# A change to a kernel

A Trainium2 kernel in raw Bass for eight cores. Each change is traced through the code before it is run; then its result is given, and at the end why.

## The inputs

The reference program's inputs, by name, type and shape, before any split over the cores:

~~~text
x: float32 [2, 256, 512]
ctx_2048: float32 [2, 4096, 512]
mask_1xSxS2_ff0: float32 [1, 256, 4096]
L0_xattn_Wq: float32 [512, 2048]
L0_xattn_bq: float32 [2048]
L0_xattn_Wk: float32 [512, 512]
L0_xattn_bk: float32 [512]
L0_xattn_Wv: float32 [512, 512]
L0_xattn_bv: float32 [512]
L0_xattn_Wo: float32 [2048, 512]
L0_xattn_qn_w: float32 [128]
L0_xattn_kn_w: float32 [128]
L0_attn_wq: float32 [512, 512]
L0_attn_wk: float32 [512, 512]
L0_attn_wv: float32 [512, 512]
L0_attn_wo: float32 [512, 512]
L0_attn_lambda_q1: float32 [16]
L0_attn_lambda_k1: float32 [16]
L0_attn_lambda_q2: float32 [16]
L0_attn_lambda_k2: float32 [16]
L0_attn_subln_w: float32 [32]
L0_ffn_w_gate_up: float32 [4096, 512]
L0_ffn_w_proj: float32 [512, 2048]
~~~

## The kernel

This version passes the check below. Parts that the changes do not touch are left out, as marked.

~~~python
from contextlib import ExitStack
import concourse.bass as bass
from concourse import mybir
F32 = mybir.dt.float32
F32R = mybir.dt.float32r
BF16 = mybir.dt.bfloat16
ALU = mybir.AluOpType
ACT = mybir.ActivationFunctionType
AX = mybir.AxisListType
P = 128
BANK = 512
B, S, D = 2, 256, 512
SE = 4096
NH, NKV, HD = 16, 4, 128
GROUP = NH // NKV
DC = D // P
QT = S // P
CORES = 8
SHARE = CORES // B
ROWS = S // SHARE
LN_EPS = 1e-5
PARTS = 4
ER = SE // PARTS
ET = ER // P
ECH = ER // BANK
UNITS = NKV * QT
USC = ECH * GROUP
SCORES = UNITS * USC
STEPS = UNITS * ET
LEAD = USC + GROUP + 2
HUGE = 3.0e38
DH, DE = 16, 32
DHEADS = D // DE
HC = P // DE
LAMBDA_INIT = 0.8 - 0.6 * 2.718281828459045 ** (-0.3 * 12)
H = 4 * D
QG = 64
NG = D // QG
GU_PIECES = 2 * H // P
PIECES = GU_PIECES + DC * (H // BANK)
FT = H // P
FFN_EPS = 2.0 ** -23
class Memory:
    def __init__(self, nc, ctx, tag):
        self.nc, self.ctx, self.tag = nc, ctx, tag
        self.sems = []
        ctx.callback(self.clear)
    def clear(self):
        if self.sems:
            self.nc.clear_and_free_semaphores(self.sems)
            self.nc.all_engine_barrier()
    def sb(self, name, shape, dt=F32):
        return self.ctx.enter_context(self.nc.sbuf_tensor(f"{self.tag}_{name}", shape, dt))
    def ps(self, name, shape=(P, BANK), dt=F32):
        return self.ctx.enter_context(self.nc.psum_tensor(f"{self.tag}_{name}", list(shape), dt))
    def sem(self, name):
        self.sems.append(self.nc.alloc_semaphore(f"{self.tag}_{name}"))
        return self.sems[-1]
def f32(ap):
    return ap.bitcast(F32)
def cross_order():
    order = []
    ternary_lag = {"Qa": 2, "Qb": 6, "Qc": 7, "Qd": 8, "Qe": 11, "Qf": 13}
    def ternary(step):
        for what, lag in ternary_lag.items():
            i, early = divmod(step - lag, 4)
            if early == 0 and 0 <= i < PIECES:
                order.append((what, 0, i))
    early = {47: "C0", 48: "C1", 49: "C2", 50: "K0", 52: "K1", 54: "X0 K2", 56: "V0 C3 X1", 57: "K3", 58: "V1 C4 X2",
             60: "V2 C5 X3", 61: "K4"}
    first = ("C0 M0 C1 K0 M1 K1 C2 V0 X0 L0 V1 X1 N0 K2 w0 D0 V2 C3 G0 X2 w1 G1 w2 K3 G2 Y0 C4 G3 Y1 w3 G4 Y2 G5 Y3 "
# ... lines 72 to 75 left out
    def add(part, text):
        for word in text.split():
            order.append((word[0], part, int(word[1:])))
    exponentials = (0, 1, 3, 4)
    for part in range(PARTS):
        last = part == PARTS - 1
# ... lines 82 to 123 left out
def cross_attention_stage(nc, ident, ident16, neghalf, headeps, ones, p, mask_sb, o, tw, ins, q_dram, ternary_dram,
                          dw, dw_in, diff_inputs):
    d_kT, d_v, d_qm, fold, subs = diff_inputs
    x_dram, context, mask, Wq, bq, Wkv, bk, bv, Wo, ffn_w = (
        ins[n] for n in ("x", "context", "mask", "Wq", "bq", "Wkv", "bk", "bv", "Wo", "ffn_w"))
    order = cross_order()
    with ExitStack() as ctx:
# ... lines 131 to 157 left out
        def take(*shape):
            n = shape[0] * (shape[1] if len(shape) > 1 else 1)
            taken[0] += n
            a = tw[:, taken[0] - n:taken[0]]
            return a if len(shape) == 1 else a.rearrange("p (a b) -> p a b", b=shape[1])
        lam, prod, dots, lexp, ldiff, factor, sub, half1, half, fold1, d_stats, d_mv, d_veps, d_rstd = (
            take(*shape) for shape in ((4, DH), (2, DH), (2,), (2,), (1,), (1,), (1,), (2 * HC,), (2 * HC,), (ROWS,),
                                       (QT, 6), (QT, 2), (QT,), (QT,)))
# ... lines 166 to 188 left out
        part_sum = m.sb("part_sum", [P, 2, GROUP])
        diff = m.sb("diff", [P, 2, GROUP])
        alpha = m.sb("alpha", [P, 2, GROUP])
        tw16 = m.sb("tw16", [P, 3, BANK], BF16)
        tsign = m.sb("tsign", [P, BANK], BF16)
        tabs = m.sb("tabs", [P, NG])
        tscale = m.sb("tscale", [P, 2, NG], BF16)
        tlimit = m.sb("tlimit", [P, NG])
        tbig = m.sb("tbig", [P, BANK], BF16)
        that = m.sb("that", [P, BANK], BF16)
        tr = m.sb("tr", [P, BANK], BF16)
        trT = m.sb("trT", [P, 2, BANK], BF16)
        ps_s = [m.ps(f"ps_s{i}") for i in range(2)]
        ps_pT = [m.ps(f"ps_pT{i}") for i in range(2)]
        ps_oT = m.ps("ps_oT")
        ps_k = m.ps("ps_k")
        ps_v = m.ps("ps_v")
        ps_turn = m.ps("ps_turn")
# ... lines 207 to 271 left out
        init_done = m.sem("init_done")
# ... lines 273 to 299 left out
        d_v_ps = m.sem("d_v_ps")
        dve_waited = m.sem("dve_waited")
        tw_in = m.sem("tw_in")
        tw16_done = m.sem("tw16_done")
        tsign_done = m.sem("tsign_done")
        tabsolute_done = m.sem("tabsolute_done")
        tabs_done = m.sem("tabs_done")
        tscale_done = m.sem("tscale_done")
        tlimit_done = m.sem("tlimit_done")
        tbig_done = m.sem("tbig_done")
        tmag_done = m.sem("tmag_done")
        that_done = m.sem("that_done")
        tdelta_done = m.sem("tdelta_done")
        tr_done = m.sem("tr_done")
        trT_ps = m.sem("trT_ps")
        trT_done = m.sem("trT_done")
        t_stored = [m.sem(f"t_stored{i}") for i in range(2)]
        block = ctx.enter_context(nc.Block())
        def heads(a):
            return a.rearrange("p (h d) -> p h d", d=HD)
        def over_heads(a):
            return a.unsqueeze(2).to_broadcast([P, GROUP, HD])
        def grouped(a):
            return a.rearrange("p (g k) -> p g k", k=QG)
        def over_group(a):
            return a.unsqueeze(2).to_broadcast([P, NG, QG])
        @block.sync
        def _(sp):
            def load_context(tile):
                if tile < PARTS * ET:
                    if tile >= 2:
                        sp.wait_ge(cT_lo_done, tile - 1)
                    sp.dma_start(c_in[:, tile % 2, :], context[tile].rearrange("p c n -> p (c n)"))\
                      .then_inc(ctx_in[tile % 2], 16)
            def load_queries(n):
                if n < PARTS * UNITS:
                    sp.wait_ge(s_ps, (n - 1) * USC)
                    if n < 4:
                        sp.wait_ge(q_stored[n % 2], UNITS // 2 * 16)
                    sp.dma_start(f32(q[:, n % 2]), q_dram[n % UNITS].rearrange("a p n -> p a n"))\
                      .then_inc(q_in[n % 2], 16)
            def load_mask(part):
                if part >= 1:
                    sp.wait_ge(scored, part * SCORES)
                else:
                    sp.wait_ge(qb_done, UNITS)
                for t in range(QT):
                    sp.dma_start(mask_sb[:, t, :], mask[t * P:(t + 1) * P, part * ER:(part + 1) * ER])\
                      .then_inc(mask_in, 16)
            def load_ternary(k):
                if k < PIECES:
                    if k >= 1:
                        sp.wait_ge(tw16_done, k)
                    sp.dma_start(tw[:, :], ffn_w[k]).then_inc(tw_in, 16)
            def load_output_weights(pair):
                sp.wait_ge(cT_lo_done, PARTS * ET)
                sp.wait_ge(w_lo_done, 2 * DC + 2 * pair)
                sp.dma_start(wo_raw[:, :, :], Wo[pair]).then_inc(wo_in, 16)
# ... lines 358 to 367 left out
            def load_query_bias(g):
                cols = slice(g * BANK, (g + 1) * BANK)
                sp.dma_start(bq_sb[:, cols], bq[cols].partition_broadcast(P)).then_inc(bq_in, 16)
# ... lines 371 to 385 left out
            for what, part, i in order:
# ... lines 387 to 395 left out
                elif what == "S" and i % USC == USC - 1:
# ... lines 397 to 399 left out
                    if i == SCORES - 1 and part == PARTS - 1:
                        sp.wait_ge(scored, PARTS * SCORES)
                        sp.dma_start(dw[0], ins["dweights"][0]).then_inc(dw_in[0], 16)
                        sp.wait_ge(tr_done, PIECES)
                        for k in range(4):
                            sp.dma_start(lam[:, k, :], ins["lambdas"][k].partition_broadcast(P))\
                              .then_inc(d_small_in, 16)
                        sp.dma_start(sub, ins["subln_w"]).then_inc(d_small_in, 16)
                elif what == "X" and part * ET + i == PARTS * ET - 1:
                    load_output_weights(0)
                elif what == "Qa":
                    load_ternary(i + 1)
                elif what == "Qf":
                    sp.wait_ge(trT_done, i + 1)
                    sp.dma_start(ternary_dram[i], trT[:, i % 2, :]).then_inc(t_stored[i % 2], 16)
                elif what == "P" and i % 2 == 1 and i + 1 < NH:
                    load_output_weights((i + 1) // 2)
                elif what == "O" and i == 2 * QT - 1:
# ... lines 418 to 420 left out
                elif what == "T" and part == PARTS - 1 and i == STEPS - ET - 1:
                    sp.wait_ge(pT_ps, PARTS * STEPS - ET)
                    for k in (1, 2):
                        sp.dma_start(dw[k], ins["dweights"][k]).then_inc(dw_in[k], 16)
            for i in range(2):
                sp.wait_ge(t_stored[i], PIECES // 2 * 16)
        @block.tensor
        def _(pe):
            turn_free = []
            v_free = []
            def wait_free(free, sem, count):
                for waited in free:
                    pe.wait_ge(*waited)
                free[:] = [(sem, count)]
            def keep_busy(n):
                for _ in range(n):
                    nc.tensor.matmul(ps_oT[:, 0:P], ident16[:, :], ident16[:, :], start=True, stop=True)
            def project(tile, ps, slot, done):
                pe.wait_ge(cT_lo_done, tile + 1)
                n = 0
                for c in range(DC):
                    if tile == 0:
                        if slot == 0 and c >= 1:
                            keep_busy(14)
                        pe.wait_ge(w_lo_done, slot * DC + c + 1)
                    for a, w in ((cT_hi, w_hi), (cT_hi, w_lo), (cT_lo, w_hi)):
                        last = nc.tensor.matmul(ps[:, :], a[:, tile % 3, c, :], w[slot][:, c, :],
# ... lines 448 to 450 left out
            for what, part, i in order:
# ... lines 452 to 544 left out
                elif what == "J":
                    unit = part * UNITS + i
                    pe.wait_ge(oT_done, unit + 1)
                    wait_free(turn_free, oN_done, unit + 1)
                    for r in range(GROUP):
                        last = nc.tensor.transpose(ps_turn[:, r * P:(r + 1) * P], oT[:, r * P:(r + 1) * P],
                                                   ident[:, :])
                    last.then_inc(oN_ps, 1)
                elif what == "Qf":
                    pe.wait_ge(tr_done, i + 1)
                    wait_free(v_free, trT_done, i + 1)
                    for c in range(DC):
                        last = nc.tensor.transpose(ps_v[:, :].bitcast(BF16)[:, c * P:(c + 1) * P],
                                                   tr[:, c * P:(c + 1) * P], ident16[:, :])
                    last.then_inc(trT_ps, 1)
                elif what == "O":
                    pe.wait_ge(joined, part * UNITS + i + 1)
                    wait_free(turn_free, oF_lo_done, i + 1)
                    for r in range(GROUP):
                        last = nc.tensor.transpose(ps_turn[:, r * P:(r + 1) * P], o[:, i, r * HD:(r + 1) * HD],
                                                   ident[:, :])
                    last.then_inc(oF_ps, 1)
                elif what == "Z":
# ... lines 568 to 570 left out
                    if i < QT:
                        pe.wait_ge(ssq_done, PARTS * ET)
                        for waited in v_free:
                            pe.wait_ge(*waited)
                    for r in range(GROUP):
# ... lines 576 to 580 left out
                elif what == "b":
                    pe.wait_ge(scored, PARTS * SCORES)
                    for _ in range(i):
                        nc.tensor.matmul(ps_s[1][:, 0:P], ident16[:, :], ident16[:, :], start=True, stop=True)
                elif what == "h":
                    pe.wait_ge(d_xn_done, i + 1)
                    pe.wait_ge(scored, PARTS * SCORES)
                    if i >= 1:
                        pe.wait_ge(d_xT_done, i)
# ... lines 590 to 623 left out
        def _(act):
            def split(slot):
                for c in range(DC):
                    act.wait_ge(w_in[slot][c], 16)
                    nc.scalar.copy(w_hi[slot][:, c, :], w_raw[slot][:, c, :]).then_inc(w_hi_done, 1)
            for what, part, i in order:
# ... lines 630 to 689 left out
                elif what == "B":
# ... lines 691 to 694 left out
                    nc.scalar.activation(alpha[:, unit % 2, :], diff[:, unit % 2, :], ACT.Exp).then_inc(alpha_done, 1)
                    nc.scalar.copy(max_old[:, i, :], max_new[:, i, :]).then_inc(max_kept, 1)
                elif what == "H":
                    n = part * STEPS + i
                    act.wait_ge(pT_ps, n + 1)
                    if n >= 2:
                        act.wait_ge(pv_done, n - 1)
                    nc.scalar.copy(pT_hi[:, n % 2, :], ps_pT[n % 2][:, :]).then_inc(pT_hi_done, 1)
                elif what == "U":
                    unit = part * UNITS + i
                    act.wait_ge(pv_done, (unit + 1) * ET)
                    if unit >= 1:
                        act.wait_ge(oN_ps, unit)
                    nc.scalar.copy(oT[:, :], ps_oT[:, :]).then_inc(oT_done, 1)
                elif what == "J" and part < PARTS - 1:
                    unit = part * UNITS + i
                    act.wait_ge(oN_ps, unit + 1)
                    if unit >= 1:
                        act.wait_ge(joined, unit)
                    nc.scalar.copy(oN[:, :], ps_turn[:, :]).then_inc(oN_done, 1)
                elif what == "Qb":
                    act.wait_ge(tw16_done, i + 1)
                    if i >= 1:
                        act.wait_ge(that_done, i)
                    nc.scalar.activation(tbig[:, :], tw16[:, i % 3, :], ACT.Abs).then_inc(tabsolute_done, 1)
                    nc.scalar.activation(tsign[:, :], tw16[:, i % 3, :], ACT.Sign).then_inc(tsign_done, 1)
                elif what == "Qf":
                    act.wait_ge(trT_ps, i + 1)
                    if i >= 2:
                        act.wait_ge(t_stored[i % 2], i // 2 * 16)
                    nc.scalar.copy(trT[:, i % 2, :], ps_v[:, :].bitcast(BF16)[:, 0:BANK]).then_inc(trT_done, 1)
                elif what == "P":
                    g, r = i // GROUP, i % GROUP
                    if g >= 2:
                        act.wait_ge(y_ps, (g - 1) * QT)
                    else:
                        act.wait_ge(v_ps, PARTS * ET)
                    act.wait_ge(wo_in, (i // 2 + 1) * 16)
                    nc.scalar.copy(w_hi[g % 2][:, r, :], wo_raw[:, i % 2, :]).then_inc(w_hi_done, 1)
                elif what == "O":
                    act.wait_ge(oF_ps, i + 1)
# ... lines 736 to 756 left out
        def _(dve):
            def split(slot):
                for c in range(DC):
                    dve.wait_ge(w_hi_done, slot * DC + c + 1)
                    nc.vector.tensor_tensor(w_lo[slot][:, c, :], w_raw[slot][:, c, :], f32(w_hi[slot][:, c, :]),
                                            ALU.subtract).then_inc(w_lo_done, 1)
            for what, part, i in order:
# ... lines 764 to 843 left out
                elif what == "S":
# ... lines 845 to 847 left out
                    if i == 0:
                        dve.wait_ge(mask_in, (part + 1) * QT * 16)
                        dve.wait_ge(init_done, 3)
                        dve.wait_ge(wq_lo_done, NKV * DC)
                        if part >= 1:
# ... lines 853 to 871 left out
                elif what == "H":
                    n = part * STEPS + i
                    dve.wait_ge(pT_hi_done, n + 1)
                    nc.vector.tensor_tensor(pT_lo[:, n % 2, :], ps_pT[n % 2][:, :], f32(pT_hi[:, n % 2, :]),
                                            ALU.subtract).then_inc(pT_lo_done, 1)
                elif what == "Qb":
                    slot = i % 2
                    dve.wait_ge(tw16_done, i + 1)
                    nc.vector.tensor_reduce(tabs[:, :], grouped(tw16[:, i % 3, :]), AX.X, ALU.add,
                                            apply_absolute_value=True).then_inc(tabs_done, 1)
                    dve.wait_ge(tabs_done, i + 1)
                    if i >= 1:
                        dve.wait_ge(tmag_done, i)
                    nc.vector.tensor_scalar(tscale[:, slot, :], tabs[:, :], 1.0 / QG, 1e-8, ALU.mult, ALU.max)\
                      .then_inc(tscale_done, 1)
                    dve.wait_ge(tscale_done, i + 1)
                    nc.vector.tensor_scalar(tlimit[:, :], tscale[:, slot, :], 257.0 / 512.0, None, ALU.mult)\
                      .then_inc(tlimit_done, 1)
                elif what == "Qc":
                    dve.wait_ge(tlimit_done, i + 1)
                    dve.wait_ge(tabsolute_done, i + 1)
                    nc.vector.tensor_tensor(grouped(tbig[:, :]), grouped(tbig[:, :]), over_group(tlimit[:, :]),
                                            ALU.is_gt).then_inc(tbig_done, 1)
                elif what == "Qe":
                    dve.wait_ge(tdelta_done, i + 1)
                    if i >= 1:
                        dve.wait_ge(trT_ps, i)
                    nc.vector.tensor_tensor(tr[:, :], tw16[:, i % 3, :], that[:, :], ALU.add).then_inc(tr_done, 1)
                elif what == "P":
                    slot, r = i // GROUP % 2, i % GROUP
                    dve.wait_ge(w_hi_done, 2 * DC + i + 1)
                    nc.vector.tensor_tensor(w_lo[slot][:, r, :], wo_raw[:, i % 2, :], f32(w_hi[slot][:, r, :]),
                                            ALU.subtract).then_inc(w_lo_done, 1)
                elif what == "U" and part == PARTS - 1:
                    dve.wait_ge(total_done, part * UNITS + i + 1)
                    nc.vector.reciprocal(rtotal[:, i, :], total[:, i, :]).then_inc(rtotal_done, 1)
                elif what == "J" and part == PARTS - 1:
# ... lines 909 to 912 left out
                    nc.vector.tensor_tensor(heads(oN[:, :]), heads(ps_turn[:, :]), over_heads(rtotal[:, i, :]),
                                            ALU.mult).then_inc(oN_done, 1)
                    dve.wait_ge(oN_done, unit + 1)
                    dve.wait_ge(o_scaled, unit + 1)
                    nc.vector.tensor_tensor(o[:, i, :], o[:, i, :], oN[:, :], ALU.add).then_inc(joined, 1)
                elif what == "O":
# ... lines 919 to 921 left out
                    nc.vector.scalar_tensor_tensor(oF_lo[:, :], ps_turn[:, :], bv_sb[:, i // QT:i // QT + 1],
                                                   f32(oF_hi[:, :]), ALU.add, ALU.subtract).then_inc(oF_lo_done, 1)
                elif what == "c":
                    dve.wait_ge(scored, PARTS * SCORES)
                    dve.wait_ge(tw16_done, PIECES)
                    nc.vector.tensor_reduce(half1, ident[:, :].rearrange("p (j c) -> p j c", c=DH), AX.X, ALU.add)\
                      .then_inc(d_setup, 1)
                    dve.wait_ge(d_setup, 1)
                    nc.vector.tensor_scalar(half, half1, float(DH) ** -0.5, None, ALU.mult).then_inc(d_setup, 1)
                    nc.vector.tensor_tensor(fold1, ident[:, 0:ROWS], ident[:, ROWS:2 * ROWS], ALU.add)\
                      .then_inc(d_setup, 1)
                    dve.wait_ge(d_small_in, 80)
                    nc.vector.tensor_tensor(prod, lam[:, 0:4:2, :], lam[:, 1:4:2, :], ALU.mult).then_inc(d_setup, 1)
                    dve.wait_ge(d_setup, 4)
                    nc.vector.reduce_sum(dots, prod, axis=AX.X).then_inc(d_setup, 1)
                    dve.wait_ge(lexp_done, 1)
                    nc.vector.tensor_tensor(ldiff, lexp[:, 1:2], lexp[:, 0:1], ALU.subtract).then_inc(d_setup, 1)
                    nc.vector.memset(factor[0:ROWS, :], 1.0).then_inc(d_setup, 1)
                    dve.wait_ge(d_setup, 7)
                    nc.vector.tensor_scalar(factor[ROWS:P, :], ldiff[ROWS:P, :], -LAMBDA_INIT, None, ALU.add)\
                      .then_inc(d_setup, 1)
                    dve.wait_ge(d_setup, 8)
                    nc.vector.tensor_scalar(fold, fold1, factor[:, 0:1], None, ALU.mult).then_inc(d_setup, 1)
                    nc.vector.tensor_scalar(subs, sub, 1.0 - LAMBDA_INIT, None, ALU.mult).then_inc(d_setup, 1)
                elif what == "n":
                    dve.wait_ge(y_ps, UNITS - QT + i + 1)
# ... lines 948 to 955 left out
                    nc.vector.tensor_scalar(d_xn[:, i, :], o[:, i, :], d_mv[:, i, 0:1], d_rstd[:, i:i + 1],
                                            ALU.subtract, ALU.mult).then_inc(d_xn_done, 1)
                elif what == "m":
                    dve.wait_ge(d_q_ps, i + 1)
                    dve.wait_ge(pT_ps, PARTS * STEPS)
                    for j in range(2):
                        nc.vector.tensor_tensor(d_qm[:, 2 * i + j], d_ps_q[i][:, j * ROWS:(j + 1) * ROWS].unsqueeze(1)
# ... lines 963 to 966 left out
        def _(pool):
            nc.gpsimd.memset(neghalf[:, :], -0.5).then_inc(ready, 1)
            nc.gpsimd.memset(headeps[:, :], HD * 1e-6).then_inc(ready, 1)
            nc.gpsimd.memset(ones[:, :], 1.0).then_inc(ready, 1)
            nc.gpsimd.memset(ident[:, :], 0.0).then_inc(cleared, 1)
            nc.gpsimd.memset(ident16[:, :], 0.0).then_inc(cleared, 1)
            pool.wait_ge(cleared, 2)
            for a in (ident, ident16):
                nc.gpsimd.affine_select(out=a[:, :], in_=a[:, :], compare_op=ALU.not_equal, fill=1.0, base=0,
                                        pattern=[[-1, P]], channel_multiplier=1).then_inc(ready, 1)
            nc.gpsimd.memset(total[:, :, :], 0.0).then_inc(init_done, 1)
            nc.gpsimd.memset(max_old[:, :, :], HUGE).then_inc(init_done, 1)
            pool.wait_ge(ready, 5)
            pool.wait_ge(init_done, 2)
            for what, part, i in order:
                if what == "L":
# ... lines 983 to 989 left out
                elif what == "G":
# ... lines 991 to 996 left out
                    nc.gpsimd.tensor_tensor(heads(qn[:, slot, :]), heads(qb[:, slot, :]), over_heads(qrs[:, :]),
                                            ALU.mult).then_inc(qn_done, 1)
                elif what == "I":
                    pool.wait_ge(qT_ps, UNITS)
                    nc.gpsimd.memset(o[:, :, :], 0.0).then_inc(init_done, 1)
                    pool.wait_ge(init_done, 3)
                elif what == "K":
                    tile = part * ET + i
# ... lines 1005 to 1031 left out
                elif what == "J" and part < PARTS - 1:
                    unit = part * UNITS + i
                    pool.wait_ge(alpha_done, unit + 1)
                    nc.gpsimd.tensor_tensor(heads(o[:, i, :]), heads(o[:, i, :]), over_heads(alpha[:, unit % 2, :]),
                                            ALU.mult).then_inc(o_scaled, 1)
                    pool.wait_ge(o_scaled, unit + 1)
                    pool.wait_ge(oN_done, unit + 1)
                    nc.gpsimd.tensor_tensor(o[:, i, :], o[:, i, :], oN[:, :], ALU.add).then_inc(joined, 1)
                elif what == "Qa":
                    pool.wait_ge(tw_in, (i + 1) * 16)
                    if i >= 3:
                        pool.wait_ge(tr_done, i - 2)
                    nc.gpsimd.tensor_copy(tw16[:, i % 3, :], tw[:, :]).then_inc(tw16_done, 1)
                elif what == "n":
                    pool.wait_ge(d_mv_done, i + 1)
                    nc.gpsimd.tensor_scalar(d_veps[:, i:i + 1], d_mv[:, i, 1:2], LN_EPS, None, ALU.add)\
                      .then_inc(d_veps_done, 1)
                    pool.wait_ge(d_veps_done, i + 1)
                    nc.gpsimd.tensor_tensor(d_rstd[:, i:i + 1], d_veps[:, i:i + 1], neghalf[:, 0:1], ALU.pow)\
                      .then_inc(d_rstd_done, 1)
                elif what == "Qd":
                    slot = i % 2
                    pool.wait_ge(tbig_done, i + 1)
                    if i >= 1:
                        pool.wait_ge(tr_done, i)
                    nc.gpsimd.tensor_tensor(grouped(that[:, :]), grouped(tbig[:, :]),
                                            over_group(tscale[:, slot, :]), ALU.mult).then_inc(tmag_done, 1)
                    pool.wait_ge(tmag_done, i + 1)
                    pool.wait_ge(tsign_done, i + 1)
                    nc.gpsimd.tensor_tensor(that[:, :], that[:, :], tsign[:, :], ALU.mult).then_inc(that_done, 1)
                    pool.wait_ge(that_done, i + 1)
                    nc.gpsimd.tensor_tensor(that[:, :], that[:, :], tw16[:, i % 3, :], ALU.subtract)\
                      .then_inc(tdelta_done, 1)
def tail_stage(nc, ident, ident16, neghalf, ones, x1, spare, diff_inputs, dw_o_dram, dw_o_in, ternary_dram, out, stored):
    kT, v, qm, fold, subs = diff_inputs
    with ExitStack() as ctx:
# ... lines 1068 to 1091 left out
        NB = 4
        HB = FT * ROWS // NB
# ... lines 1094 to 1145 left out
        PAIRS = DHEADS // 2
# ... lines 1147 to 1157 left out
        UT = HB // ROWS
        @block.sync
        def _(sp):
            sp.dma_start(dw_o[:, :, :], dw_o_dram).then_inc(dw_o_in, 16)
            for i in range(4):
                n = GU_PIECES // 4
                sp.dma_start(gu[:, i * n:(i + 1) * n].rearrange("p k c n -> p k (c n)"),
                             ternary_dram[i * n:(i + 1) * n].rearrange("k p n -> p k n")).then_inc(gu_in, 16)
            sp.dma_start(pr[:, :].rearrange("p k c n -> p k (c n)"),
                         ternary_dram[GU_PIECES:PIECES].rearrange("k p n -> p k n")).then_inc(pr_in, 16)
            sp.wait_ge(res_done, 1)
            sp.dma_start(out, res[:, :]).then_inc(stored, 16)
            sp.wait_ge(stored, 16)
        @block.vector
        def _(dve):
            def negated_max(n):
                dve.wait_ge(s_ps, n + 1)
                nc.vector.tensor_reduce(nmax[:, 2 * n:2 * n + 2], ps_s[n % 3][:, :].rearrange("p (h s) -> p h s", h=2),
                                        AX.X, ALU.max, negate=True).then_inc(nmax_done, 1)
            def turning(n):
                dve.wait_ge(exp_done, n + 1)
                nc.vector.reciprocal(rsum[:, 2 * n:2 * n + 2], sums[:, 2 * n:2 * n + 2]).then_inc(rsum_done, 1)
                dve.wait_ge(rsum_done, n + 1)
                nc.vector.tensor_tensor(turn[:, 2 * n:2 * n + 2, :], fold[:, :].unsqueeze(1)
                                        .to_broadcast([P, 2, ROWS]), rsum[:, 2 * n:2 * n + 2].unsqueeze(2)
                                        .to_broadcast([P, 2, ROWS]), ALU.mult).then_inc(turn_done, 1)
            def per_head(a):
                return a.rearrange("p (h e) -> p h e", e=DE)
            def head_norm(i):
                half_heads = slice(i * DHEADS // 2, (i + 1) * DHEADS // 2)
                cols = slice(i * D // 2, (i + 1) * D // 2)
                dve.wait_ge(sq_done, i + 1)
                nc.vector.reduce_sum(ssq[:, half_heads], per_head(sq[:, cols]), axis=AX.X).then_inc(ssq_done, 1)
                dve.wait_ge(ssq_done, i + 1)
                nc.vector.tensor_scalar(var[:, half_heads], ssq[:, half_heads], 1.0 / DE, 1e-5, ALU.mult, ALU.add)\
                  .then_inc(var_done, 1)
# ... lines 1194 to 1225 left out
            def sigmoid(n):
                dve.wait_ge(en_done, n + 1)
                nc.vector.tensor_scalar(en1[:, n, :], en[:, n, :], 1.0, None, ALU.add).then_inc(en1_done, 1)
                dve.wait_ge(en1_done, n + 1)
                nc.vector.reciprocal(sig[:, n, :], en1[:, n, :]).then_inc(sig_done, 1)
                dve.wait_ge(sig_done, n + 1)
                nc.vector.tensor_tensor(gs[:, n, :], ps_g[n], sig[:, n, :], ALU.mult).then_inc(gs_done, 1)
            def hidden(n):
                dve.wait_ge(gs_done, n + 1)
                dve.wait_ge(u_ps, n + 1)
                nc.vector.tensor_tensor(h[:, n, :], ps_u[n], gs[:, n, :], ALU.mult).then_inc(h_done, 1)
# ... lines 1237 to 1250 left out
        def _(pool):
            for i in range(2):
                half_heads = slice(i * DHEADS // 2, (i + 1) * DHEADS // 2)
                pool.wait_ge(var_done, i + 1)
                nc.gpsimd.tensor_tensor(rs[:, half_heads], var[:, half_heads], neghalf[0:ROWS, half_heads], ALU.pow)\
                  .then_inc(rs_done, 1)
            pool.wait_ge(mv_done, 1)
            nc.gpsimd.tensor_scalar(veps[:, :], mv[:, 1:2], LN_EPS, None, ALU.add).then_inc(veps_done, 1)
            pool.wait_ge(veps_done, 1)
            nc.gpsimd.tensor_tensor(rstd[:, :], veps[:, :], neghalf[0:ROWS, 0:1], ALU.pow).then_inc(rstd_done, 1)
            for n in range(NB):
                pool.wait_ge(hb_done[0], n + 1)
                nc.gpsimd.tensor_tensor(hr[:, n, :], h[:, n, :], hb[0][:, n, :], ALU.subtract).then_inc(hr_done, 1)
                pool.wait_ge(hb_done[1], n + 1)
                nc.gpsimd.tensor_tensor(hb[2][:, n, :], hr[:, n, :], hb[1][:, n, :], ALU.subtract)\
                  .then_inc(hb_done[2], 1)
            pool.wait_ge(fvar_done, 1)
            nc.gpsimd.tensor_tensor(finv[:, :], fvar[:, :], neghalf[0:ROWS, 0:1], ALU.pow).then_inc(finv_done, 1)
        @block.scalar
        def _(act):
            def exponentials(n):
                act.wait_ge(nmax_done, n + 1)
                for j in range(2):
                    i = 2 * n + j
                    last = nc.scalar.activation(e[:, i, :], ps_s[n % 3][:, j * S:(j + 1) * S], ACT.Exp,
                                                bias=nmax[:, i:i + 1], accum_out=sums[:, i:i + 1])
                last.then_inc(exp_done, 1)
            def unload(n):
                act.wait_ge(cT_ps, n + 1)
                nc.scalar.copy(cT[:, 2 * n:2 * n + 2].rearrange("p h t n -> p (h t n)"),
                               ps_c[n % 2][:, 0:2 * QT * ROWS]).then_inc(cT_done, 1)
            def squares(i):
                act.wait_ge(o_ps, i + 1)
                nc.scalar.activation(sq[:, i * D // 2:(i + 1) * D // 2], ps_o[i][0:ROWS, 0:D // 2], ACT.Square)\
                  .then_inc(sq_done, 1)
            for n in range(PAIRS):
                exponentials(n)
                if n >= 1:
                    unload(n - 1)
                if n == PAIRS // 2 + 1:
                    squares(0)
            unload(PAIRS - 1)
            squares(1)
            for i in range(2):
                act.wait_ge(yT_ps, i + 1)
                nc.scalar.activation(yT[:, i * DC // 2:(i + 1) * DC // 2, :].rearrange("p c n -> p (c n)"),
                                     ps_yT[i][:, 0:DC // 2 * ROWS], ACT.Copy, scale=subs[:, 0:1]).then_inc(yT_done, 1)
            act.wait_ge(zT_ps, 1)
            nc.scalar.copy(zb[0][:, :, :].rearrange("p c n -> p (c n)"), ps_zT[:, 0:DC * ROWS]).then_inc(zb_done[0], 1)
            act.wait_ge(zr_done, 1)
            nc.scalar.copy(zb[1][:, :, :], zr[:, :, :]).then_inc(zb_done[1], 1)
            def gate(n):
                act.wait_ge(g_ps, n + 1)
                nc.scalar.activation(en[:, n, :], ps_g[n], ACT.Exp, scale=-1.0).then_inc(en_done, 1)
            def parts(n):
                act.wait_ge(h_done, n + 1)
                nc.scalar.copy(hb[0][:, n, :], h[:, n, :]).then_inc(hb_done[0], 1)
                nc.scalar.activation(hsq[:, n, :], h[:, n, :], ACT.Square).then_inc(hsq_done, 1)
                act.wait_ge(hr_done, n + 1)
                nc.scalar.copy(hb[1][:, n, :], hr[:, n, :]).then_inc(hb_done[1], 1)
            for n in range(NB):
                gate(n)
            for n in range(NB):
                parts(n)
        @block.tensor
        def _(pe):
            def score(n):
                a = n * 2 // HC
                if n >= 3:
                    pe.wait_ge(exp_done, n - 2)
                for j in range(2):
                    i = (2 * n + j) % HC
                    last = nc.tensor.matmul(ps_s[n % 3][:, j * S:(j + 1) * S],
                                            qm[:, a, 2 * i:2 * i + 2, :].rearrange("p j n -> p (j n)"), kT[:, a, :],
                                            start=True, stop=True)
                last.then_inc(s_ps, 1)
            def transpose(n):
                pe.wait_ge(turn_done, n + 1)
                if n >= 2:
                    pe.wait_ge(cT_done, n - 1)
                for j in range(2):
                    for t in range(QT):
                        k = (j * QT + t) * ROWS
                        last = nc.tensor.matmul(ps_c[n % 2][:, k:k + ROWS], e[:, 2 * n + j, t * P:(t + 1) * P],
                                                turn[:, 2 * n + j, :], start=True, stop=True)
                last.then_inc(cT_ps, 1)
            def weigh(n):
                pe.wait_ge(cT_done, n + 1)
                for j in range(2):
                    i = 2 * n + j
                    for t in range(QT):
                        k = i % (DHEADS // 2) * DE
                        last = nc.tensor.matmul(ps_o[2 * i // DHEADS][0:ROWS, k:k + DE], cT[:, i, t, :],
                                                v[:, t, i * DE:(i + 1) * DE], start=(t == 0), stop=(t == QT - 1))
                if n % (PAIRS // 2) == PAIRS // 2 - 1:
                    last.then_inc(o_ps, 1)
# ... lines 1347 to 1355 left out
            def keep_busy(n):
                for _ in range(n):
                    nc.tensor.matmul(ps_idle[:, 0:P], ident16[:, :], ident16[:, :], start=True, stop=True)
# ... lines 1359 to 1399 left out
            def squares_sum(n):
                pe.wait_ge(hsq_done, n + 1)
                for i in range(UT):
                    last = nc.tensor.matmul(ps_sum[0:ROWS, 0:2], hsq[:, n, i * ROWS:(i + 1) * ROWS], ones[:, 0:2],
                                            start=(n == 0 and i == 0), stop=(n == NB - 1 and i == UT - 1))
                return last
            def down(n):
                pe.wait_ge(hb_done[2], n + 1)
                for i in range(UT):
                    t = n * UT + i
                    k, c = t // DC, t % DC
                    for part in hb:
                        last = nc.tensor.matmul(ps_f[0:ROWS, :], part[:, n, i * ROWS:(i + 1) * ROWS],
                                                pr[:, k * DC:(k + 1) * DC, c, :],
                                                start=(t == 0 and part is hb[0]), stop=(t == FT - 1 and part is hb[2]))
                return last
# ... lines 1416 to 1424 left out
def perceiver_layer(nc, ins, out):
    with ExitStack() as ctx:
        m = Memory(nc, ctx, "all")
        ident = m.sb("ident", [P, P])
        ident16 = m.sb("ident16", [P, P], BF16)
# ... lines 1430 to 1435 left out
        tw = m.sb("tw", [P, BANK])
# ... lines 1437 to 1445 left out
        q_dram = nc.dram_tensor("q_dram", (UNITS, 2, P, BANK), F32, kind="Internal").ap()
        ternary_dram = nc.dram_tensor("ternary_dram", (PIECES, P, BANK), BF16, kind="Internal").ap()
# ... lines 1448 to 1451 left out
def build_program(nc, shapes):
    ins = {name: nc.dram_tensor(f"in_{name}", shape, F32, kind="ExternalInput").ap() for name, shape in shapes.items()}
    out = nc.dram_tensor("out", (ROWS, D), F32, kind="ExternalOutput").ap()
    perceiver_layer(nc, ins, out)
def kernel(x, ctx_2048, mask_1xSxS2_ff0, L0_xattn_Wq, L0_xattn_bq, L0_xattn_Wk, L0_xattn_bk, L0_xattn_Wv,
# ... lines 1457 to 1462 left out
    def chunked(w):
        return np.asarray(w).reshape(DC, P, -1).transpose(1, 0, 2)
    x, mask = np.asarray(x), np.asarray(mask_1xSxS2_ff0)[0]
    proj = np.asarray(L0_ffn_w_proj).reshape(DC, P, DC, BANK).transpose(2, 0, 1, 3)
    shared = {
# ... lines 1468 to 1476 left out
        "lambdas": np.stack([np.asarray(l) for l in (L0_attn_lambda_q1, L0_attn_lambda_k1, L0_attn_lambda_q2,
                                                      L0_attn_lambda_k2)]),
        "subln_w": np.tile(np.asarray(L0_attn_subln_w), P // DE).reshape(P, 1),
        "ffn_w": np.concatenate([np.asarray(L0_ffn_w_gate_up).reshape(GU_PIECES, P, D), proj.reshape(-1, P, BANK)]),
    }
    context = [np.asarray(c).reshape(SE // P, P, DC, P).transpose(0, 3, 2, 1) for c in np.asarray(ctx_2048)]
    arrays = []
    for core in range(CORES):
# ... lines 1485 to 1497 left out
~~~

## The check

Each version is built for the chip and then run in the instruction-level simulator with its race detector on. The run must end, and the outputs must be finite and agree with the reference within bounds. A version can fail by a data race, a semaphore race, a deadlock, NaN or inf, wrong values, a read of memory that it has not written, or a refusal by the build. The simulator fills memory that was never written with NaN and refuses most reads of bytes that still belong to an earlier tile. The race detector takes semaphore waits and drains, with what follows from them, as order. Queue order serves between TensorE's matmuls and transposes, except in the row-tile case below; on another engine it does not order a compute instruction's write after an earlier compute instruction's read, whatever the distance. It also counts as data races, when nothing orders them, two engines on one PSUM bank and 32-partition quadrant, reads included; two matmuls from different row tiles of one tiling mode into one bank and quadrant; and two Pool instructions in which different Q7 cores both read or both write the same 16 partitions, the cores being counted from each operand's start partition. A wait on an engine's compute instruction covers its earlier compute instructions. Most reads of SBUF or PSUM bytes last written under another tensor's name are refused, padding included.

## Change 1, to the kernel above

~~~diff
--- before.py
+++ after.py
@@ -60,12 +60,13 @@
     return ap.bitcast(F32)
 def cross_order():
     order = []
-    ternary_lag = {"Qa": 2, "Qb": 6, "Qc": 7, "Qd": 8, "Qe": 11, "Qf": 13}
+    ternary_lag = {"Qb": 3, "Qc": 5, "Qd": 6, "Qe": 7, "Qf": 8, "Qg": 11}
+    per_part = PIECES // PARTS
+    ternary_begin = [p * STEPS + 13 * j // 4 for p in range(PARTS) for j in range(per_part)]
     def ternary(step):
         for what, lag in ternary_lag.items():
-            i, early = divmod(step - lag, 4)
-            if early == 0 and 0 <= i < PIECES:
-                order.append((what, 0, i))
+            if step - lag in ternary_begin:
+                order.append((what, 0, ternary_begin.index(step - lag)))
     early = {47: "C0", 48: "C1", 49: "C2", 50: "K0", 52: "K1", 54: "X0 K2", 56: "V0 C3 X1", 57: "K3", 58: "V1 C4 X2",
              60: "V2 C5 X3", 61: "K4"}
     first = ("C0 M0 C1 K0 M1 K1 C2 V0 X0 L0 V1 X1 N0 K2 w0 D0 V2 C3 G0 X2 w1 G1 w2 K3 G2 Y0 C4 G3 Y1 w3 G4 Y2 G5 Y3 "
@@ -189,15 +190,13 @@
         part_sum = m.sb("part_sum", [P, 2, GROUP])
         diff = m.sb("diff", [P, 2, GROUP])
         alpha = m.sb("alpha", [P, 2, GROUP])
-        tw16 = m.sb("tw16", [P, 3, BANK], BF16)
-        tsign = m.sb("tsign", [P, BANK], BF16)
-        tabs = m.sb("tabs", [P, NG])
-        tscale = m.sb("tscale", [P, 2, NG], BF16)
-        tlimit = m.sb("tlimit", [P, NG])
-        tbig = m.sb("tbig", [P, BANK], BF16)
-        that = m.sb("that", [P, BANK], BF16)
-        tr = m.sb("tr", [P, BANK], BF16)
-        trT = m.sb("trT", [P, 2, BANK], BF16)
+        tabs = m.sb("tabs", [P, 2, BANK], BF16)
+        tsign = m.sb("tsign", [P, 2, BANK], BF16)
+        tscale = m.sb("tscale", [P, BANK], BF16)
+        tdelta = m.sb("tdelta", [P, BANK], BF16)
+        tkeep = m.sb("tkeep", [P, BANK], BF16)
+        tr = m.sb("tr", [P, 2, BANK], BF16)
+        blocks = m.sb("blocks", [P, P], BF16)
         ps_s = [m.ps(f"ps_s{i}") for i in range(2)]
         ps_pT = [m.ps(f"ps_pT{i}") for i in range(2)]
         ps_oT = m.ps("ps_oT")
@@ -300,29 +299,24 @@
         d_v_ps = m.sem("d_v_ps")
         dve_waited = m.sem("dve_waited")
         tw_in = m.sem("tw_in")
-        tw16_done = m.sem("tw16_done")
+        blocks_done = m.sem("blocks_done")
+        tabs_done = m.sem("tabs_done")
         tsign_done = m.sem("tsign_done")
-        tabsolute_done = m.sem("tabsolute_done")
-        tabs_done = m.sem("tabs_done")
+        tsum_ps = m.sem("tsum_ps")
         tscale_done = m.sem("tscale_done")
-        tlimit_done = m.sem("tlimit_done")
-        tbig_done = m.sem("tbig_done")
-        tmag_done = m.sem("tmag_done")
-        that_done = m.sem("that_done")
         tdelta_done = m.sem("tdelta_done")
+        tkeep_done = m.sem("tkeep_done")
+        tkept_done = m.sem("tkept_done")
+        tback_done = m.sem("tback_done")
         tr_done = m.sem("tr_done")
-        trT_ps = m.sem("trT_ps")
-        trT_done = m.sem("trT_done")
         t_stored = [m.sem(f"t_stored{i}") for i in range(2)]
         block = ctx.enter_context(nc.Block())
         def heads(a):
             return a.rearrange("p (h d) -> p h d", d=HD)
+        def tsum_bank(i):
+            return ps_turn if i >= PIECES - PIECES // PARTS else ps_v
         def over_heads(a):
             return a.unsqueeze(2).to_broadcast([P, GROUP, HD])
-        def grouped(a):
-            return a.rearrange("p (g k) -> p g k", k=QG)
-        def over_group(a):
-            return a.unsqueeze(2).to_broadcast([P, NG, QG])
         @block.sync
         def _(sp):
             def load_context(tile):
@@ -349,7 +343,7 @@
             def load_ternary(k):
                 if k < PIECES:
                     if k >= 1:
-                        sp.wait_ge(tw16_done, k)
+                        sp.wait_ge(tsign_done, k)
                     sp.dma_start(tw[:, :], ffn_w[k]).then_inc(tw_in, 16)
             def load_output_weights(pair):
                 sp.wait_ge(cT_lo_done, PARTS * ET)
@@ -407,11 +401,11 @@
                         sp.dma_start(sub, ins["subln_w"]).then_inc(d_small_in, 16)
                 elif what == "X" and part * ET + i == PARTS * ET - 1:
                     load_output_weights(0)
-                elif what == "Qa":
+                elif what == "Qb":
                     load_ternary(i + 1)
-                elif what == "Qf":
-                    sp.wait_ge(trT_done, i + 1)
-                    sp.dma_start(ternary_dram[i], trT[:, i % 2, :]).then_inc(t_stored[i % 2], 16)
+                elif what == "Qg":
+                    sp.wait_ge(tr_done, i + 1)
+                    sp.dma_start(ternary_dram[i], tr[:, i % 2, :]).then_inc(t_stored[i % 2], 16)
                 elif what == "P" and i % 2 == 1 and i + 1 < NH:
                     load_output_weights((i + 1) // 2)
                 elif what == "O" and i == 2 * QT - 1:
@@ -550,13 +544,11 @@
                         last = nc.tensor.transpose(ps_turn[:, r * P:(r + 1) * P], oT[:, r * P:(r + 1) * P],
                                                    ident[:, :])
                     last.then_inc(oN_ps, 1)
-                elif what == "Qf":
-                    pe.wait_ge(tr_done, i + 1)
-                    wait_free(v_free, trT_done, i + 1)
-                    for c in range(DC):
-                        last = nc.tensor.transpose(ps_v[:, :].bitcast(BF16)[:, c * P:(c + 1) * P],
-                                                   tr[:, c * P:(c + 1) * P], ident16[:, :])
-                    last.then_inc(trT_ps, 1)
+                elif what == "Qc":
+                    pe.wait_ge(tabs_done, i + 1)
+                    wait_free(turn_free if tsum_bank(i) is ps_turn else v_free, tscale_done, i + 1)
+                    nc.tensor.matmul(tsum_bank(i)[:, :], blocks[:, :], tabs[:, i % 2, :], start=True, stop=True)\
+                      .then_inc(tsum_ps, 1)
                 elif what == "O":
                     pe.wait_ge(joined, part * UNITS + i + 1)
                     wait_free(turn_free, oF_lo_done, i + 1)
@@ -713,16 +705,13 @@
                         act.wait_ge(joined, unit)
                     nc.scalar.copy(oN[:, :], ps_turn[:, :]).then_inc(oN_done, 1)
                 elif what == "Qb":
-                    act.wait_ge(tw16_done, i + 1)
-                    if i >= 1:
-                        act.wait_ge(that_done, i)
-                    nc.scalar.activation(tbig[:, :], tw16[:, i % 3, :], ACT.Abs).then_inc(tabsolute_done, 1)
-                    nc.scalar.activation(tsign[:, :], tw16[:, i % 3, :], ACT.Sign).then_inc(tsign_done, 1)
-                elif what == "Qf":
-                    act.wait_ge(trT_ps, i + 1)
+                    act.wait_ge(tw_in, (i + 1) * 16)
                     if i >= 2:
-                        act.wait_ge(t_stored[i % 2], i // 2 * 16)
-                    nc.scalar.copy(trT[:, i % 2, :], ps_v[:, :].bitcast(BF16)[:, 0:BANK]).then_inc(trT_done, 1)
+                        act.wait_ge(tback_done, i - 1)
+                    nc.scalar.activation(tabs[:, i % 2, :], tw[:, :], ACT.Abs).then_inc(tabs_done, 1)
+                    if i >= 2:
+                        act.wait_ge(tkept_done, i - 1)
+                    nc.scalar.activation(tsign[:, i % 2, :], tw[:, :], ACT.Sign).then_inc(tsign_done, 1)
                 elif what == "P":
                     g, r = i // GROUP, i % GROUP
                     if g >= 2:
@@ -874,29 +863,16 @@
                     dve.wait_ge(pT_hi_done, n + 1)
                     nc.vector.tensor_tensor(pT_lo[:, n % 2, :], ps_pT[n % 2][:, :], f32(pT_hi[:, n % 2, :]),
                                             ALU.subtract).then_inc(pT_lo_done, 1)
-                elif what == "Qb":
-                    slot = i % 2
-                    dve.wait_ge(tw16_done, i + 1)
-                    nc.vector.tensor_reduce(tabs[:, :], grouped(tw16[:, i % 3, :]), AX.X, ALU.add,
-                                            apply_absolute_value=True).then_inc(tabs_done, 1)
-                    dve.wait_ge(tabs_done, i + 1)
+                elif what == "Qc":
+                    dve.wait_ge(tsum_ps, i + 1)
                     if i >= 1:
-                        dve.wait_ge(tmag_done, i)
-                    nc.vector.tensor_scalar(tscale[:, slot, :], tabs[:, :], 1.0 / QG, 1e-8, ALU.mult, ALU.max)\
+                        dve.wait_ge(tdelta_done, i)
+                    nc.vector.tensor_scalar(tscale[:, :], tsum_bank(i)[:, :], 1.0 / QG, 1e-8, ALU.mult, ALU.max)\
                       .then_inc(tscale_done, 1)
-                    dve.wait_ge(tscale_done, i + 1)
-                    nc.vector.tensor_scalar(tlimit[:, :], tscale[:, slot, :], 257.0 / 512.0, None, ALU.mult)\
-                      .then_inc(tlimit_done, 1)
-                elif what == "Qc":
-                    dve.wait_ge(tlimit_done, i + 1)
-                    dve.wait_ge(tabsolute_done, i + 1)
-                    nc.vector.tensor_tensor(grouped(tbig[:, :]), grouped(tbig[:, :]), over_group(tlimit[:, :]),
-                                            ALU.is_gt).then_inc(tbig_done, 1)
                 elif what == "Qe":
                     dve.wait_ge(tdelta_done, i + 1)
-                    if i >= 1:
-                        dve.wait_ge(trT_ps, i)
-                    nc.vector.tensor_tensor(tr[:, :], tw16[:, i % 3, :], that[:, :], ALU.add).then_inc(tr_done, 1)
+                    nc.vector.tensor_tensor(tkeep[:, :], tabs[:, i % 2, :], tdelta[:, :], ALU.is_gt)\
+                      .then_inc(tkeep_done, 1)
                 elif what == "P":
                     slot, r = i // GROUP % 2, i % GROUP
                     dve.wait_ge(w_hi_done, 2 * DC + i + 1)
@@ -923,7 +899,7 @@
                                                    f32(oF_hi[:, :]), ALU.add, ALU.subtract).then_inc(oF_lo_done, 1)
                 elif what == "c":
                     dve.wait_ge(scored, PARTS * SCORES)
-                    dve.wait_ge(tw16_done, PIECES)
+                    dve.wait_ge(tsign_done, PIECES)
                     nc.vector.tensor_reduce(half1, ident[:, :].rearrange("p (j c) -> p j c", c=DH), AX.X, ALU.add)\
                       .then_inc(d_setup, 1)
                     dve.wait_ge(d_setup, 1)
@@ -970,12 +946,19 @@
             nc.gpsimd.memset(ones[:, :], 1.0).then_inc(ready, 1)
             nc.gpsimd.memset(ident[:, :], 0.0).then_inc(cleared, 1)
             nc.gpsimd.memset(ident16[:, :], 0.0).then_inc(cleared, 1)
+            nc.gpsimd.memset(blocks[:, :], 0.0).then_inc(blocks_done, 1)
             pool.wait_ge(cleared, 2)
             for a in (ident, ident16):
                 nc.gpsimd.affine_select(out=a[:, :], in_=a[:, :], compare_op=ALU.not_equal, fill=1.0, base=0,
                                         pattern=[[-1, P]], channel_multiplier=1).then_inc(ready, 1)
             nc.gpsimd.memset(total[:, :, :], 0.0).then_inc(init_done, 1)
             nc.gpsimd.memset(max_old[:, :, :], HUGE).then_inc(init_done, 1)
+            pool.wait_ge(blocks_done, 1)
+            pool.wait_ge(init_done, 2)
+            for half in range(2):
+                nc.gpsimd.memset(blocks[half * QG:(half + 1) * QG, half * QG:(half + 1) * QG], 1.0)\
+                  .then_inc(blocks_done, 1)
+            pool.wait_ge(blocks_done, 3)
             pool.wait_ge(ready, 5)
             pool.wait_ge(init_done, 2)
             for what, part, i in order:
@@ -1037,11 +1020,6 @@
                     pool.wait_ge(o_scaled, unit + 1)
                     pool.wait_ge(oN_done, unit + 1)
                     nc.gpsimd.tensor_tensor(o[:, i, :], o[:, i, :], oN[:, :], ALU.add).then_inc(joined, 1)
-                elif what == "Qa":
-                    pool.wait_ge(tw_in, (i + 1) * 16)
-                    if i >= 3:
-                        pool.wait_ge(tr_done, i - 2)
-                    nc.gpsimd.tensor_copy(tw16[:, i % 3, :], tw[:, :]).then_inc(tw16_done, 1)
                 elif what == "n":
                     pool.wait_ge(d_mv_done, i + 1)
                     nc.gpsimd.tensor_scalar(d_veps[:, i:i + 1], d_mv[:, i, 1:2], LN_EPS, None, ALU.add)\
@@ -1050,18 +1028,23 @@
                     nc.gpsimd.tensor_tensor(d_rstd[:, i:i + 1], d_veps[:, i:i + 1], neghalf[:, 0:1], ALU.pow)\
                       .then_inc(d_rstd_done, 1)
                 elif what == "Qd":
-                    slot = i % 2
-                    pool.wait_ge(tbig_done, i + 1)
+                    pool.wait_ge(tscale_done, i + 1)
                     if i >= 1:
                         pool.wait_ge(tr_done, i)
-                    nc.gpsimd.tensor_tensor(grouped(that[:, :]), grouped(tbig[:, :]),
-                                            over_group(tscale[:, slot, :]), ALU.mult).then_inc(tmag_done, 1)
-                    pool.wait_ge(tmag_done, i + 1)
+                    nc.gpsimd.tensor_tensor(tdelta[:, :], tscale[:, :], tabs[:, i % 2, :], ALU.subtract)\
+                      .then_inc(tdelta_done, 1)
+                elif what == "Qf":
+                    pool.wait_ge(tkeep_done, i + 1)
+                    nc.gpsimd.tensor_tensor(tdelta[:, :], tabs[:, i % 2, :], tdelta[:, :], ALU.add)\
+                      .then_inc(tback_done, 1)
                     pool.wait_ge(tsign_done, i + 1)
-                    nc.gpsimd.tensor_tensor(that[:, :], that[:, :], tsign[:, :], ALU.mult).then_inc(that_done, 1)
-                    pool.wait_ge(that_done, i + 1)
-                    nc.gpsimd.tensor_tensor(that[:, :], that[:, :], tw16[:, i % 3, :], ALU.subtract)\
-                      .then_inc(tdelta_done, 1)
+                    nc.gpsimd.tensor_tensor(tkeep[:, :], tkeep[:, :], tsign[:, i % 2, :], ALU.mult)\
+                      .then_inc(tkept_done, 1)
+                    pool.wait_ge(tback_done, i + 1)
+                    pool.wait_ge(tkept_done, i + 1)
+                    if i >= 2:
+                        pool.wait_ge(t_stored[i % 2], i // 2 * 16)
+                    nc.gpsimd.tensor_tensor(tr[:, i % 2, :], tdelta[:, :], tkeep[:, :], ALU.mult).then_inc(tr_done, 1)
 def tail_stage(nc, ident, ident16, neghalf, ones, x1, spare, diff_inputs, dw_o_dram, dw_o_in, ternary_dram, out, stored):
     kT, v, qm, fold, subs = diff_inputs
     with ExitStack() as ctx:
@@ -1477,7 +1460,8 @@
         "lambdas": np.stack([np.asarray(l) for l in (L0_attn_lambda_q1, L0_attn_lambda_k1, L0_attn_lambda_q2,
                                                       L0_attn_lambda_k2)]),
         "subln_w": np.tile(np.asarray(L0_attn_subln_w), P // DE).reshape(P, 1),
-        "ffn_w": np.concatenate([np.asarray(L0_ffn_w_gate_up).reshape(GU_PIECES, P, D), proj.reshape(-1, P, BANK)]),
+        "ffn_w": np.concatenate([np.asarray(L0_ffn_w_gate_up).reshape(GU_PIECES, P, D), proj.reshape(-1, P, BANK)])
+        .reshape(PIECES, P, DC, P).transpose(0, 3, 2, 1).reshape(PIECES, P, BANK),
     }
     context = [np.asarray(c).reshape(SE // P, P, DC, P).transpose(0, 3, 2, 1) for c in np.asarray(ctx_2048)]
     arrays = []
~~~

### Trace

1. Hunks in order.
   - `cross_order`: new lags Qb 3, Qc 5, Qd 6, Qe 7, Qf 8, Qg 11; start steps now come from `ternary_begin`.
   - Buffers: `tw16`, `tlimit`, `tbig`, `that` and `trT` go. `tabs`, `tsign` and `tr` get two slots, `tscale` is full width, and `tdelta`, `tkeep` and `blocks` are new.
   - Semaphores: eight go, five come; `tsum_bank` is added.
   - SP: `tw` reload waits on `tsign_done`; the store moves to Qg and reads `tr`.
   - PE: one ones-block matmul into `ps_v` or `ps_turn` replaces four transposes.
   - ACT: Abs and Sign read `tw` directly; the copy out of `ps_v` goes.
   - DVE: Qc makes the scale from PSUM, Qe the comparison; "c" waits on `tsign_done`.
   - Pool: `blocks` setup, Qd, and a new Qf; Qa goes.
   - Host: `ffn_w` is transposed per piece.

2. Schedule. GU_PIECES = 32 and DC·4 = 16, so PIECES = 48 and `per_part` = 12. STEPS = 8·8 = 64. The starts within a part are 0, 3, 6, 9, 13, 16, 19, 22, 26, 29, 32, 35: distinct, so `index` is unambiguous. The last piece starts at 192+35 = 227 and its Qg falls at 238, below 256. The calls of `ternary` lie in left-out lines of cross_order; nothing printed cuts them short.

3. Deadlock: does a wait need a later entry of the order? Two starts apart differ by at least 6, neighbours by at least 3.
   - ACT Qb(i) at b+3 waits `tback_done` i-1, from Qf(i-2) at no later than b-6+8 = b+2: earlier.
   - DVE Qc(i) at b+5 needs Qd(i-1) at b+3 or before.
   - Pool Qd(i) at b+6 needs Qf(i-1) at b+5 or before.
   - Pool Qf(i) at b+8 needs the store Qg(i-2) at b+5 or before.
   - `tw_in` for piece i comes from SP at Qb(i-1).

   Every edge points back or into the same entry, so these waits form no cycle.

4. SP stops at the last S on `tr_done, PIECES`. Piece 47 needs stores up to Qg(45), at 221+11 = 232, and the load issued at Qb(46), step 227. If the last S came before 232, the queues would block each other. Its placement is in left-out lines; LEAD = 14 suggests about step 241. No printed line puts it earlier.

5. `blocks` setup on Pool. The second memset starts at partition 64, so counted from the operand's start, cores 0 to 3 write 64–127, where other Pool writes used cores 4 to 7. Is that ordered against its neighbours? Before it stand `pool.wait_ge(blocks_done, 1)` and `pool.wait_ge(init_done, 2)`. The second is reached only after the `total` and `max_old` memsets, and covers the affine selects and earlier memsets. The two halves touch different partitions. After them `pool.wait_ge(blocks_done, 3)` holds every later Pool instruction. The Trainium skill says consecutive Pool instructions are no barrier between Q7 cores; these waits supply it.

6. Does PE read `blocks` before it is written? Qc itself waits only on `tabs_done`, which ACT raises, not Pool. The first Qc is at step 5 of part 0. DVE's first S waits `init_done, 3`, which Pool increments at I, after its `blocks_done, 3` wait. PE's earlier P·V work depends on those scores, and the queries it multiplies come from Pool's `qn`. PE's own waits for these are in left-out lines, but the data flow requires them. No unwritten read is shown.

7. Piece 0, then 2, through the SBUF buffers.
   - `tabs[0]` is read by PE, Pool Qd, DVE Qe and Pool Qf. ACT's overwrite for piece 2 waits `tback_done` 1, which follows `tkeep_done`, `tdelta_done`, `tscale_done` and `tsum_ps` of piece 0: all four readers.
   - `tsign[0]` is overwritten after `tkept_done` 1, its only reader.
   - `tscale` for piece 1 waits `tdelta_done` 1, its reader.
   - `tdelta`: Qf updates it in place after `tkeep_done`, so DVE has finished reading. Qd of the next piece waits `tr_done`.
   - `tkeep`: DVE's next write waits `tdelta_done` i+1, which Pool issued only after `tr_done` i.
   - The final product waits both `tback_done` and `tkept_done`.
   - `tr[i % 2]` waits `t_stored[i % 2]` ≥ i//2·16; for i = 47 that is 23·16, all earlier stores of its parity, so one DMA per semaphore is in flight.

   All pairs are ordered by semaphores rather than by queue position.

8. `tw`. The reload waits `tsign_done, k`; Sign follows Abs on ACT, so both reads are covered. Later `tw` becomes scratch: SP's `lam` load waits `tr_done, PIECES`, DVE "c" waits `tsign_done, PIECES`, and `lexp` needs `dots`, which follow that DVE wait. Pool no longer reads `tw`. The removed `tw16_done` wait is therefore fully replaced.

9. PSUM. Pieces 0–35 use `ps_v`, 36–47 `ps_turn`. `wait_free` first waits for the previous reader, then records `(tscale_done, i + 1)`, so the next V, J or O waits for DVE's read. DVE reads only after `tsum_ps`. The matmul is one group, `start=True`, 512 fp32, exactly one bank. Another user of `ps_turn` outside `turn_free` in part 3 is not printed. Z still waits on `v_free`.

10. Layout. The host puts in[i, n, c, a] at partition a, column c·128+n. The old path stored `tr[n, c·128+a]` transposed to that same place, so the DRAM format is unchanged. The 64-wide groups ran along c·128+a; they are now partitions 0–63 and 64–127, which `blocks` sums and broadcasts.

11. Values. Is |w| > s-|w| the same as |w| > 257/512·s? From s/2 up to s the difference is exact in bf16, and below s/2 the rounded difference is at least s/2, so the new test is |w| > s/2. The next bf16 above s/2 is larger by at least 1/255, above the old margin of 1/256, so the sets agree. For kept entries, |w| + bf16(s-|w|) times sign equals the old w + bf16(s·sign - w); dropped ones give 0. Abs and Sign of the fp32 input match those of its bf16 rounding, apart from underflow. A different fp32 sum order may flip a rare scale by one bf16 step, which is slight.

12. Legality and space. Pool touches only SBUF; DVE takes one PSUM input; bf16 operands match in the matmul. SBUF per partition goes from 9312 to 9472 bytes, a growth of 160. Semaphores fall by three.

13. Forecast. No fault follows from the printed lines. The riskiest new access is the Pool memset at partition 64 with shifted cores, closed by `pool.wait_ge(init_done, 2)` before and `pool.wait_ge(blocks_done, 3)` after. Residual doubt lies in the unseen order around the last S and in unseen users of `ps_turn`. A pass is expected.

Verdict before the run: it passes the check (chance of passing: 86 in 100).

### Result

The version passed the check. It also gave the right result on a Trainium2 chip.

## Why change 1 passed

A near version failed with a data race:

~~~text
RaceCondition: Serialization hazard (Pool instruction with Q7 core 4 writing SBUF partitions 64-79 then Pool instruction with Q7 core 0 writing SBUF partitions 64-79): the earlier instruction is Pool instruction #15 and engine Pool is only synchronized with Pool instructions through #10 when the current instruction issues; two Q7 cores both reading, or both writing, the same 16 SBUF partitions at the same time can corrupt data and hang the Pool engine (seen on trn2 hardware). Make the Pool engine wait for the earlier instruction's completion before it issues the current one.
Earlier instruction:
[cut]
~~~

From that version to this one:

~~~diff
--- before.py
+++ after.py
@@ -314,4 +314,6 @@
         def heads(a):
             return a.rearrange("p (h d) -> p h d", d=HD)
+        def tsum_bank(i):
+            return ps_turn if i >= PIECES - PIECES // PARTS else ps_v
         def over_heads(a):
             return a.unsqueeze(2).to_broadcast([P, GROUP, HD])
@@ -545,6 +547,6 @@
                 elif what == "Qc":
                     pe.wait_ge(tabs_done, i + 1)
-                    wait_free(v_free, tscale_done, i + 1)
-                    nc.tensor.matmul(ps_v[:, :], blocks[:, :], tabs[:, i % 2, :], start=True, stop=True)\
+                    wait_free(turn_free if tsum_bank(i) is ps_turn else v_free, tscale_done, i + 1)
+                    nc.tensor.matmul(tsum_bank(i)[:, :], blocks[:, :], tabs[:, i % 2, :], start=True, stop=True)\
                       .then_inc(tsum_ps, 1)
                 elif what == "O":
@@ -866,5 +868,5 @@
                     if i >= 1:
                         dve.wait_ge(tdelta_done, i)
-                    nc.vector.tensor_scalar(tscale[:, :], ps_v[:, :], 1.0 / QG, 1e-8, ALU.mult, ALU.max)\
+                    nc.vector.tensor_scalar(tscale[:, :], tsum_bank(i)[:, :], 1.0 / QG, 1e-8, ALU.mult, ALU.max)\
                       .then_inc(tscale_done, 1)
                 elif what == "Qe":
@@ -953,4 +955,5 @@
             nc.gpsimd.memset(max_old[:, :, :], HUGE).then_inc(init_done, 1)
             pool.wait_ge(blocks_done, 1)
+            pool.wait_ge(init_done, 2)
             for half in range(2):
                 nc.gpsimd.memset(blocks[half * QG:(half + 1) * QG, half * QG:(half + 1) * QG], 1.0)\
~~~

The easiest place to break is the `blocks` setup on Pool. `blocks[half * QG:(half + 1) * QG, ...]` with `half` = 1 starts at partition 64, so Q7 cores 0 to 3 write partitions 64 to 127. The full-height memsets before it had cores 4 to 7 writing those partitions. Program order on Pool does not hold one core back for another.

The added `pool.wait_ge(init_done, 2)` keeps it right. Both increments come from the `total` and `max_old` memsets, and by the check a wait on a compute instruction covers the engine's earlier compute instructions.

The near version had only `pool.wait_ge(blocks_done, 1)`, which covers Pool through the zeroing of `blocks`. The message agrees: core 4 then core 0 write 64-79, and Pool is synchronized through #10 while the earlier instruction is #15. Likely #10 is the `blocks` memset and #15 the `max_old` memset. From one to the other come a wait, two affine selects and two memsets.

The rule comes from the message and the check, which count cores from the operand's start. The skill page adds that consecutive Pool instructions are no barrier. The near version on a chip: not run.

The trace in hindsight. The forecast was right, and step 5 decided it: it counted the cores from partition 64 and named the wait that covers the earlier memsets.

Step 8 has a false clause, "Pool no longer reads `tw`". `d_mv` and `d_veps` are taken from `tw`, and Pool's "n" branch reads both. What Pool no longer does is read `tw` as a weight piece, so the conclusion about `tw16_done` stands.

Step 6 has a false word in "Qc itself waits only on `tabs_done`": Qc also calls `wait_free`, which waits for the last recorded reader of its bank, as step 9 says. The argument of step 6 does not need the word "only".

The numbers recount: 48 pieces, last start 227, last Qg 238, 9312 to 9472 bytes, eight semaphores removed and five added.

Steps 2, 4, 6 and 9 rested partly on left-out lines; "about step 241" was a guess. The pass settles the doubts about a deadlock at the last S, an unwritten `blocks` read and other `ps_turn` users in the simulator; the chip run gave right values.

To carry over. When a change adds a Pool write that starts at a partition other than 0, count the Q7 cores from that start, and check that a wait covers the latest earlier Pool instruction that wrote the same partitions with other cores, whatever tensor it wrote.
